# A change to a kernel

A Trainium2 kernel in raw Bass. Each change is traced through the code before it is run; then its result is given, and at the end why.

## The inputs

From the reference program:

~~~python
kernel_name = 'mk_adj_preln_d4_adj_r2_fb45a6'
~~~

The reference program's inputs, by name, type and shape:

~~~text
x: float32 [8, 1024, 128]
adj: int32 [8, 1024, 1024]
L0_gnn_W: float32 [256, 128]
L0_gnn_b: float32 [128]
L1_gnn_W_msg: float32 [128, 128]
L1_gnn_W_upd: float32 [128, 128]
L1_gnn_bias: float32 [128]
L2_gnn_W: float32 [128, 128]
L2_gnn_a: float32 [1, 256]
L3_gnn_W: float32 [128, 128]
L3_gnn_a: float32 [1, 256]
~~~

## The kernel

This version passes the check below. Parts that the changes do not touch are left out, as marked.

~~~python
from contextlib import ExitStack
import numpy as np
import concourse.bass as bass
from concourse import mybir
DT = mybir.dt
ALU = mybir.AluOpType
ACT = mybir.ActivationFunctionType
AX = mybir.AxisListType
B, N, C = 8, 1024, 128
# ... lines 10 to 22 stand in the diff
    x_v = x.rearrange("b (t p) c -> b p t c", p=P)
    out_v = out.rearrange("b (t p) c -> b p t c", p=P)
    adj_v = adj.rearrange("b (t p) m -> b p t m", p=P)
    table = [nc.dram_tensor(f"h0_table{i}", [ROWS, C], f32, kind="Internal").ap() for i in range(2)]
    ctx = ExitStack()
    with ctx:
        def sb(name, shape, dt=f32):
            return ctx.enter_context(nc.sbuf_tensor(name, shape, dt))
        def ps(name, shape, dt=f32):
            return ctx.enter_context(nc.psum_tensor(name, shape, dt))
# ... lines 33 to 46 stand in the diff
        zrow = sb("zrow", [1, C])
        w0_s = sb("w0_s", [P, 2, C])
        w1m_s, w1u_s, w2_s, w3_s = (sb(n, [P, C]) for n in ("w1m_s", "w1u_s", "w2_s", "w3_s"))
        w2t, w3t = sb("w2t", [P, C]), sb("w3t", [P, C])
# ... lines 51 to 83 stand in the diff
        split3 = sb("split3", [P, T, 3], bf16)
# ... lines 85 to 93 stand in the diff
        rsum = sb("rsum", [P, T])
        mean_s = sb("mean_s", [P, C])
        ps_d = ps("ps_d", [P, N])
        ps_z = ps("ps_z", [P, 2, HALF])
        ps_t = [ps(f"ps_t{i}", [P, N], f16) for i in range(2)]
        ps_zb = ps_z[0:6, 1, :].bitcast(bf16)
        s_w = sem("s_w")
        s_iota = sem("s_iota")
# ... lines 102 to 104 left out
        s_wsd = sem("s_wsd")
        s_wsc = sem("s_wsc")
# ... lines 107 to 113 stand in the diff
        s_idx = sem("s_idx")
        s_rows = [sem(f"s_rows{i}") for i in range(2)]
        s_pool = sem("s_pool")
# ... lines 117 to 126 left out
        s_hi, s_rest, s_mid, s_lo = sem("s_hi"), sem("s_rest"), sem("s_mid"), sem("s_lo")
# ... lines 128 to 134 stand in the diff
        s_sp = sem("s_sp")
# ... lines 136 to 139 left out
        s_peak = sem("s_peak")
        s_z = sem("s_z")
# ... lines 142 to 150 left out
        s_chain = sem("s_chain")
        block = ctx.enter_context(nc.Block())
        def over_graphs(eng, lead0, body, last):
            lead0()
            body(0, 0, None)
            with eng.Fori(0, (B - 2) // 2) as k:
                body(2 * k + 1, 1, 2 * k)
                body(2 * k + 2, 0, 2 * k + 1)
            body(B - 1, 1, B - 2)
            last()
        @block.sync
        def _(sp):
            for dst, src in ((w0_s[:, :, :], w0.rearrange("(k p) c -> p k c", p=P)), (w1m_s[:, :], w1m),
                             (w1u_s[:, :], w1u), (w2_s[:, :], w2), (w3_s[:, :], w3)):
                sp.dma_start(dst, src).then_inc(s_w, 16)
            for dst, src in ((a2_s, a2), (a3_s, a3)):
                sp.dma_start(dst[:, :], src.rearrange("a (k c) -> (a c) k", k=2), allow_slow_non_contiguous=True).then_inc(s_w, 16)
# ... lines 168 to 184 stand in the diff
            def lead0():
# ... lines 186 to 243 stand in the diff
            A_.activation(w2t[:, :], ps_d[:, 0:P], ACT.Copy).then_inc(s_wc, 1)
            A_.activation(w3t[:, :], ps_d[:, P:2 * P], ACT.Copy).then_inc(s_wc, 1)
# ... lines 246 to 261 stand in the diff
                act.wait_ge(s_pv, 2 * d + layer - 1)
                A_.activation(vmat[:, :, 0:C], ps_d[:, :].rearrange("p (t c) -> p t c", t=T), ACT.Copy)\
                  .then_inc(s_vm, 1)
            def exps(d, layer, half, m):
                one = layer == 2
# ... lines 267 to 270 left out
                slot = u % 2
                k1, k2 = (-1.0, -SLOPE) if one else (1.0, 1.0)
                act.wait_ge(s_z, zbase + (u + 1 if one else 2 * u + 1))
                A_.activation(e_s[half][:, m, :], ps_z[:, slot if one else 0, :], ACT.Exp, scale=k1,
                              bias=bias1[:, m:m + 1]).then_inc(s_e, 1)
                if not one:
# ... lines 277 to 283 stand in the diff
                    q = half * (T // 2) + n
# ... lines 285 to 327 stand in the diff
            def mark(ins):
                ins.then_inc(s_chain, 1)
                done[0] += 1
            def step(ins):
                mark(ins)
                dve.wait_ge(s_chain, done[0])
            def clear():
# ... lines 335 to 348 stand in the diff
            mark(V.tensor_scalar(mask_neg[:, :], ident[:, :], -MASK_GAIN, None, ALU.mult))
# ... lines 350 to 355 stand in the diff
            def norm(src, dst):
                for t in range(T):
                    mark(V.bn_stats(st[:, t, :], src[:, t, :]))
                dve.wait_ge(s_chain, done[0])
                for t in range(T):
                    mark(V.bn_aggr(mv[:, t, :], st[:, t, :]))
                dve.wait_ge(s_chain, done[0])
                step(V.tensor_scalar(var[:, :], mv[:, :, 1], EPS, None, ALU.add))
                step(V.tensor_scalar(y0[:, :].bitcast(i32), var[:, :].bitcast(i32), -0.5, 1597463007.0, ALU.mult, ALU.add))
                for _ in range(3):
                    step(V.scalar_tensor_tensor(t0[:, :], y0[:, :], -0.5, y0[:, :], ALU.mult, ALU.mult))
                    step(V.tensor_tensor(t0[:, :], t0[:, :], var[:, :], ALU.mult))
                    step(V.scalar_tensor_tensor(y0[:, :], t0[:, :], 1.5, y0[:, :], ALU.add, ALU.mult))
                for t in range(T - 1):
                    mark(V.tensor_scalar(dst[:, t, :], src[:, t, :], mv[:, t, 0:1], y0[:, t:t + 1],
                                         ALU.subtract, ALU.mult))
                t = T - 1
                return V.tensor_scalar(dst[:, t, :], src[:, t, :], mv[:, t, 0:1], y0[:, t:t + 1],
# ... lines 374 to 393 stand in the diff
                dve.wait_ge(s_pt, d + 1)
                V.tensor_copy(pool_t[:, :], ps_z[:, :, :]).then_inc(s_poolt, 1)
# ... lines 396 to 399 left out
                mark(V.scalar_tensor_tensor(x_s[:, :, :], upd[:, :, :], 0.0, x_s[:, :, :], ALU.max, ALU.add))
                dve.wait_ge(s_chain, done[0])
# ... lines 402 to 408 stand in the diff
                dve.wait_ge(s_mid, d + 1)
                V.tensor_tensor(lo[:, :, :], rest[:, :, :], mid[:, :, :], ALU.subtract).then_inc(s_lo, 1)
                dve.wait_ge(s_up, d + 1)
# ... lines 412 to 418 stand in the diff
                for t in range(T):
                    mark(V.scalar_tensor_tensor(upd[:, t, :], ps_z[:, t // 4, (t % 4) * C:(t % 4 + 1) * C],
                                                rdeg[:, t:t + 1], upd[:, t, :], ALU.mult, ALU.add))
                dve.wait_ge(s_chain, done[0])
                step(V.scalar_tensor_tensor(x_s[:, :, :], upd[:, :, :], 0.0, x_s[:, :, :], ALU.max, ALU.add))
            def parts(col, dst, at):
                step(V.tensor_copy(dst[:, :, at], col))
                step(V.tensor_tensor(left[:, :], col, dst[:, :, at], ALU.subtract))
                step(V.tensor_copy(dst[:, :, at + 1], left[:, :]))
                return V.tensor_tensor(dst[:, :, at + 2], left[:, :], dst[:, :, at + 1], ALU.subtract)
# ... lines 429 to 440 stand in the diff
                    step(V.tensor_scalar(left[:, :], att[:, :, C], 0.0, None, ALU.is_equal))
                    step(V.tensor_tensor(rsum[:, :], att[:, :, C], left[:, :], ALU.add))
# ... lines 443 to 452 left out
            def layer2_end(d):
                attended(d, 2)
                V.tensor_scalar(upd[:, :, :], att[:, :, 0:C], 0.0, None, ALU.min).then_inc(s_neg, 1)
# ... lines 456 to 472 stand in the diff
                step(V.tensor_scalar(zmax[:, :], wmax[:, :], -1.0, least[:, 0:1], ALU.add, ALU.add))
                step(V.tensor_tensor(zmax[:, :], zmax[:, :], sd[:, :, 0], ALU.add))
                step(V.scalar_tensor_tensor(peak[:, :], zmax[:, :], SLOPE, zmax[:, :], ALU.mult, ALU.max))
                mark(V.tensor_tensor(ucol[:, :], sd[:, :, 0], peak[:, :], ALU.subtract))
                V.scalar_tensor_tensor(vcol[:, :], sd[:, :, 0], SLOPE, peak[:, :], ALU.mult, ALU.subtract).then_inc(s_peak, 1)
                dve.wait_ge(s_peak, d + 1)
                dve.wait_ge(s_chain, done[0])
                step(parts(ucol[:, :], split6, 0))
                parts(vcol[:, :], split6, 3).then_inc(s_sp, 1)
            def layer3_end(d):
# ... lines 483 to 485 left out
                for t in range(T):
                    i = V.scalar_tensor_tensor(x_s[:, t, :], mean_s[:, :], empty[:, t:t + 1], x_s[:, t, :],
                                               ALU.mult, ALU.add)
                    if t < T - 1:
                        mark(i)
                    else:
# ... lines 492 to 555 stand in the diff
        def _(pe):
            mm = nc.tensor.matmul
            pe.wait_ge(s_w, 16 * 9)
            pe.wait_ge(s_const, 1)
            nc.tensor.transpose(ps_d[:, 0:P], w2_s[:, :], ident[:, :]).then_inc(s_wt, 1)
            nc.tensor.transpose(ps_d[:, P:2 * P], w3_s[:, :], ident[:, :]).then_inc(s_wt, 1)
            pe.wait_ge(s_wc, 2)
            mm(ps_d[:, 0:2], w2t[:, :], a2_s[:, :], start=True, stop=True).then_inc(s_wsd, 1)
            mm(ps_d[:, 2:4], w3_s[:, :], a3_s[:, :], start=True, stop=True).then_inc(s_wsd, 1)
            pe.wait_ge(s_wsc, 2)
            def transposes(src, dst):
                for t in range(T):
                    last = nc.tensor.transpose(dst(t), src[:, t, :], ident[:, :])
                return last
            def to_d(t):
# ... lines 571 to 580 stand in the diff
                for t in range(T):
# ... lines 582 to 595 stand in the diff
                pe.wait_ge(s_htc, 3 * d + layer)
            def project(dst, w):
# ... lines 598 to 612 stand in the diff
                h_transposes(d, layer)
                for t in range(T):
                    mm(ps_z[:, 0, 2 * t:2 * t + 2], h_t[:, t * P:(t + 1) * P], wsd, start=True, stop=True)
                project(to_d, w).then_inc(s_pv, 1)
            def part_rows(value, split, n):
                pe.wait_ge(s_sp, value)
                for t in range(T):
# ... lines 620 to 629 stand in the diff
                    pe.wait_ge(s_em, 32 * d + (layer - 2) * 16 + (half + 1) * T)
                o = 16 * d + (layer - 2) * 8 + q
                if q >= 2:
                    pe.wait_ge(s_oc, o - 1)
                for m in range(T):
# ... lines 635 to 669 stand in the diff
                    sums(d, 3, 1, n)
                pe.wait_ge(s_oc, 16 * d + 15)
# ... lines 672 to 687 stand in the diff
    import concourse.bacc as bacc
# ... lines 689 to 699 left out
~~~

## The check

Each version is built for the chip and then run in the instruction-level simulator with its race detector on. The run must end, and the outputs must be finite and agree with the reference within bounds. A version can fail by a data race, a semaphore race, a deadlock, NaN or inf, wrong values, a read of memory that it has not written, or a refusal by the build. The simulator fills memory that was never written with NaN and refuses most reads of bytes that still belong to an earlier tile.

## Change 1, to the kernel above

~~~diff
--- before.py
+++ after.py
@@ -10,13 +10,19 @@
 P = 128
 T = N // P
 S = 25
-ROUNDS = (S + 7) // 8
+SLOTS = S
+ROUNDS = (SLOTS + 7) // 8
+K8 = 8 * ROUNDS
+MEM = 4
+Q = N // MEM
+PAT = 2 ** MEM
+CODE = 128
 HALF = N // 2
 SLOPE = 0.2
 EPS = 1e-5
 FP8_BIG = 2.0 ** 15
 MASK_GAIN = 2.0 ** 85
-ROWS = N + 1
+ROWS = Q * PAT + 1
 def build(nc, x, adj, w0, b0, w1m, w1u, b1, w2, a2, w3, a3, out):
     f32, f16, bf16, i32, u32, fp8 = DT.float32, DT.float16, DT.bfloat16, DT.int32, DT.uint32, DT.float8e5
     V, A_, G = nc.vector, nc.scalar, nc.gpsimd
@@ -33,14 +39,20 @@
         def sem(name):
             return ctx.enter_context(nc.semaphore(name))
         part_i = sb("part_i", [P, P], i32)
-        col_i = sb("col_i", [P, N], i32)
+        group_i = sb("group_i", [P, Q], i32)
+        member_i = sb("member_i", [P, 32], i32)
         part = sb("part", [P, P])
         ident = sb("ident", [P, P])
         ident16 = sb("ident16", [P, P], f16)
         mask_pos = sb("mask_pos", [P, P], bf16)
         mask_neg = sb("mask_neg", [P, P], bf16)
         identb = sb("identb", [P, P], bf16)
-        desc = sb("desc", [P, N], f16)
+        group = sb("group", [P, Q], f16)
+        member = sb("member", [P, 32])
+        weigh = sb("weigh", [P, 32], f16)
+        weigh_f = sb("weigh_f", [P, 32])
+        first_row = sb("first_row", [P, P], f16)
+        keep = sb("keep", [P, T, K8])
         sel_a = sb("sel_a", [P, P], bf16)
         sel_b = sb("sel_b", [P, P], bf16)
         inv_n = sb("inv_n", [P, P])
@@ -51,33 +63,47 @@
         a2_s, a3_s = sb("a2_s", [P, 2]), sb("a3_s", [P, 2])
         w2sd, w3sd = sb("w2sd", [P, 2]), sb("w3sd", [P, 2])
         b0_s, b1_s = sb("b0_s", [P, C]), sb("b1_s", [P, C])
-        adj_s = [sb(f"adj_s{i}", [P, T, N], f16) for i in range(2)]
-        mask = sb("mask", [P, T, N], fp8)
+        adj_s = sb("adj_s", [P, T, N], f16)
+        adj_l = sb("adj_l", [P, 4, N], f16)
+        adj_t = [sb(f"adj_t{i}", [P, T, N], f16) for i in range(2)]
+        mask = [sb(f"mask{i}", [P, T, N], fp8) for i in range(2)]
         x_lead = sb("x_lead", [P, T, C])
         x_s = sb("x_s", [P, T, C])
-        h0 = [sb(f"h0_{i}", [P, T, C]) for i in range(2)]
-        vals = sb("vals", [P, N], f16)
-        top = sb("top", [P, 8 * ROUNDS], f16)
-        idx = [sb(f"idx{i}", [P, 8 * ROUNDS], u32) for i in range(2)]
-        rows = [sb(f"rows{i}", [P, S, C]) for i in range(2)]
+        h0 = sb("h0", [P, T, C])
+        subsets = [sb(f"subsets{g}", [P, PAT, C]) for g in range(2)]
+        code_s = [sb(f"code_s{i}", [P, Q]) for i in range(2)]
+        code = sb("code", [P, Q])
+        top = sb("top", [P, T, K8])
+        topi = sb("topi", [P, T, K8], i32)
+        cum = sb("cum", [P, T, K8])
+        idx = [sb(f"idx{i}", [P, T, K8], u32) for i in range(2)]
+        rows = [sb(f"rows{i}", [P, SLOTS, C]) for i in range(2)]
         pool = sb("pool", [P, T, C])
-        pool_t = sb("pool_t", [P, N])
         h = sb("h", [P, T, C])
         h_t = sb("h_t", [P, N])
-        upd = sb("upd", [P, T, C])
-        hi, mid, lo = (sb(n, [P, T, C], bf16) for n in ("hi", "mid", "lo"))
-        rest = sb("rest", [P, T, C])
         vmat = sb("vmat", [P, T, C + 1])
         att = sb("att", [P, T, C + 1])
         e_s = [sb(f"e_s{i}", [P, T, HALF]) for i in range(2)]
-        e_two = [sb(f"e_two{i}", [P, HALF]) for i in range(2)]
-        rel = sb("rel", [P, N])
+        e_two = sb("e_two", [P, 2, HALF])
+        rel = e_two[:, :, :].rearrange("p a n -> p (a n)")
+        def in_e(i, k, dt=f32):
+            flat = e_s[i][:, :, :].rearrange("p t n -> p (t n)").bitcast(dt)
+            return flat[:, k * N:(k + 1) * N].rearrange("p (t c) -> p t c", t=T)
+        h0_d = in_e(0, 0)
+        pool_t = in_e(0, 1).rearrange("p t c -> p (t c)")
+        upd = in_e(1, 0)
+        rest = in_e(1, 1)
+        hi, mid, lo = (in_e(1, k, bf16) for k in (4, 5, 6))
+        def in_h(k):
+            flat = h[:, :, :].rearrange("p t c -> p (t c)").bitcast(i32)
+            return flat[:, k * T * K8:(k + 1) * T * K8].rearrange("p (t k) -> p t k", t=T)
+        subset, count, over, less = (in_h(k) for k in range(4))
         st = sb("st", [P, T, 6])
         mv = sb("mv", [P, T, 2])
         y0 = sb("y0", [P, T])
         t0 = sb("t0", [P, T])
         var = sb("var", [P, T])
-        degsum = sb("degsum", [P, T])
+        degsum = [sb(f"degsum{i}", [P, T]) for i in range(2)]
         rdeg = sb("rdeg", [P, T])
         sd = sb("sd", [P, T, 2])
         bias1, bias2 = sb("bias1", [P, T]), sb("bias2", [P, T])
@@ -85,9 +111,7 @@
         split6 = sb("split6", [P, T, 6], bf16)
         left = sb("left", [P, T])
         left2 = sb("left2", [P, T])
-        row_s = sb("row_s", [P, N], bf16)
-        row_r = sb("row_r", [P, N], bf16)
-        row_uv = sb("row_uv", [P, N], bf16)
+        row = sb("row", [P, N], bf16)
         least = sb("least", [P, 1])
         wmax, zmax, peak, ucol, vcol, empty = (sb(n, [P, T]) for n in
                                                ("wmax", "zmax", "peak", "ucol", "vcol", "empty"))
@@ -107,7 +131,14 @@
         s_zero = sem("s_zero")
         s_xl = sem("s_xl")
         s_xs = sem("s_xs")
-        s_adj = [sem(f"s_adj{i}") for i in range(2)]
+        s_adj = sem("s_adj")
+        s_lead = [sem(f"s_lead{i}") for i in range(2)]
+        s_lt = sem("s_lt")
+        s_at = sem("s_at")
+        s_code = sem("s_code")
+        s_codes = sem("s_codes")
+        s_coded = sem("s_coded")
+        s_h0d = sem("s_h0d")
         s_gate = sem("s_gate")
         s_h0 = sem("s_h0")
         s_tab = sem("s_tab")
@@ -128,7 +159,6 @@
         s_upd = sem("s_upd")
         s_msg = sem("s_msg")
         s_x1 = sem("s_x1")
-        s_tr = sem("s_tr")
         s_mask = sem("s_mask")
         s_pv = sem("s_pv")
         s_vm = sem("s_vm")
@@ -168,17 +198,20 @@
             for dst, src in ((b0_s, b0), (b1_s, b1)):
                 sp.dma_start(dst[:, :], src.rearrange("(a c) -> a c", a=1).broadcast_to([P, C])).then_inc(s_w, 16)
             def lead(b):
-                sp.wait_ge(s_h0, b)
-                sp.dma_start(x_lead[:, :, :], x_v[b]).then_inc(s_xl, 16)
+                sp.wait_ge(s_h0, 2 * b)
+                sp.dma_start(x_lead[:, :, :], x[b].rearrange("(p t) c -> p t c", t=T)).then_inc(s_xl, 16)
             def put_table(b, par):
-                sp.wait_ge(s_h0, b + 1)
-                sp.sem_inc(s_gate, 1)
-                if not (isinstance(b, int) and b < 2):
-                    sp.wait_ge(s_pool, T * (b - 1))
-                sp.dma_start(table[par][0:N, :].rearrange("(t p) c -> p t c", p=P), h0[par][:, :, :]).then_inc(s_tab, 16)
-            def dense_in(d):
+                for g in range(2):
+                    sp.wait_ge(s_h0, 2 * b + g + 1)
+                    sp.dma_start(table[par][0:Q * PAT, :].rearrange("(p g r) c -> g p (r c)", g=2, r=PAT)[g],
+                                 subsets[g][:, :, :]).then_inc(s_tab, 16)
+            def dense_in(d, par):
                 sp.wait_ge(s_out, 16 * d + 16)
                 sp.dma_start(x_s[:, :, :], x_v[d]).then_inc(s_xs, 16)
+                sp.wait_ge(s_tab, 32 * d + 32)
+                single = table[par][0:Q * PAT, :].rearrange("(t a r) c -> r a t c", a=P // MEM, r=PAT)
+                for m in range(MEM):
+                    sp.dma_start(h0_d[m:P:MEM], single[PAT // 2 >> m]).then_inc(s_h0d, 16)
             def dense_out(d):
                 sp.wait_ge(s_y, d + 1)
                 sp.dma_start(out_v[d], x_s[:, :, :]).then_inc(s_out, 16)
@@ -186,58 +219,75 @@
                 sp.sem_inc(s_out, 16)
                 sp.wait_ge(s_const, 1)
                 for i in range(2):
-                    sp.dma_start(table[i][N:ROWS, :], zrow[:, :]).then_inc(s_zero, 16)
+                    sp.dma_start(table[i][Q * PAT:ROWS, :], zrow[:, :]).then_inc(s_zero, 16)
                 lead(0)
                 put_table(0, 0)
             def body(b, par, d):
                 if d is not None:
-                    dense_in(d)
+                    dense_in(d, 1 - par)
                 if not (isinstance(b, int) and b == B - 1):
                     lead(b + 1)
                     put_table(b + 1, 1 - par)
                 if d is not None:
                     dense_out(d)
             def last():
-                dense_in(B - 1)
+                dense_in(B - 1, 1)
                 dense_out(B - 1)
             over_graphs(sp, lead0, body, last)
             sp.wait_ge(s_out, 16 * B + 16)
         @block.gpsimd
         def _(gp):
             G.iota(part_i[:, :], [[0, P]], base=0, channel_multiplier=1).then_inc(s_iota, 1)
-            G.iota(col_i[:, :], [[-1, N]], base=N, channel_multiplier=0).then_inc(s_iota, 1)
+            G.iota(group_i[:, :], [[-CODE, Q]], base=CODE * Q, channel_multiplier=0).then_inc(s_iota, 1)
+            G.iota(member_i[:, :], [[-MEM, 32]], base=0, channel_multiplier=1).then_inc(s_iota, 1)
             G.memset(ident[:, :], 0.0).then_inc(s_iota, 1)
-            gp.wait_ge(s_iota, 3)
+            gp.wait_ge(s_iota, 4)
             G.affine_select(out=ident[:, :], in_=ident[:, :], compare_op=ALU.not_equal, fill=1.0, base=0,
                             pattern=[[-1, P]], channel_multiplier=1).then_inc(s_iota, 1)
             def gate():
                 gp.sem_inc(s_gate, 1)
-            def load_adj(b, par):
-                gp.dma_start(adj_s[par][:, :, :], adj_v[b]).then_inc(s_adj[par], 16)
-            def gather(b, b_par, t):
+            def load_pair(b, i):
+                gp.dma_start(adj_l[:, i % 2 * 2:i % 2 * 2 + 2, :], adj_v[b][:, 2 * i:2 * i + 2, :])\
+                  .then_inc(s_lead[i % 2], 16)
+            def gather(b, par, t):
                 slot = t % 2
-                gp.wait_ge(s_idx, T * b + t + 1)
                 if not (isinstance(b, int) and T * b + t < 2):
                     gp.wait_ge(s_pool, T * b + t - 1)
+                    gate()
+                for r in range(SLOTS):
+                    gp.indirect_dma_start(rows[slot][:, r, :], None, table[par],
+                                          bass.IndirectOffsetOnAxis(ap=idx[par][:, t, r:r + 1], axis=0))\
+                      .then_inc(s_rows[slot], 16)
+            def pairs(b, i):
+                if not (isinstance(b, int) and b == 0 and i < 2):
+                    gp.wait_ge(s_lt, T * b + 2 * i - 2)
+                    gate()
+                load_pair(b, i)
+            def body(b, par, d):
+                more = not (isinstance(b, int) and b == B - 1)
+                if d is not None:
+                    gp.wait_ge(s_peak, d)
+                    gate()
+                    gp.dma_start(adj_s[:, :, :], adj_v[d]).then_inc(s_adj, 16)
+                if more:
+                    pairs(b + 1, 0)
+                    pairs(b + 1, 1)
+                gp.wait_ge(s_tab, 32 * b + 32)
                 gate()
-                for r in range(S):
-                    gp.indirect_dma_start(rows[slot][:, r, :], None, table[b_par],
-                                          bass.IndirectOffsetOnAxis(ap=idx[slot][:, r:r + 1], axis=0))\
-                      .then_inc(s_rows[slot], 16)
-            def body(b, par, d):
-                gp.wait_ge(s_tab, 16 * b + 16)
+                gp.wait_ge(s_idx, b + 1)
                 gate()
                 for t in range(T):
                     gather(b, par, t)
-                    if t == T - 2 and not (isinstance(b, int) and b == B - 1):
-                        if d is not None:
-                            gp.wait_ge(s_peak, d + 1)
-                            gate()
-                        load_adj(b + 1, 1 - par)
+                    if more and t in (1, 2):
+                        pairs(b + 1, t + 1)
             def lead0():
-                load_adj(0, 0)
                 gp.wait_ge(s_zero, 32)
-            over_graphs(gp, lead0, body, lambda: None)
+                for i in range(4):
+                    pairs(0, i)
+            def last():
+                gp.wait_ge(s_peak, B - 1)
+                gp.dma_start(adj_s[:, :, :], adj_v[B - 1]).then_inc(s_adj, 16)
+            over_graphs(gp, lead0, body, last)
         @block.scalar
         def _(act):
             act.wait_ge(s_wt, 2)
@@ -246,16 +296,28 @@
             act.wait_ge(s_wsd, 2)
             A_.activation(w2sd[:, :], ps_d[:, 0:2], ACT.Copy).then_inc(s_wsc, 1)
             A_.activation(w3sd[:, :], ps_d[:, 2:4], ACT.Copy).then_inc(s_wsc, 1)
-            def masks(d):
+            def lead_tile(b, par, k):
+                if k < T:
+                    act.wait_ge(s_lt, T * b + k + 1)
+                    A_.activation(adj_t[par][:, :, k * P:(k + 1) * P],
+                                  ps_t[k % 2][:, :].rearrange("p (j n) -> p j n", j=T), ACT.Copy).then_inc(s_at, 1)
+                if k > 0:
+                    act.wait_ge(s_code, T * b + k)
+                    if k > 2:
+                        act.sem_inc(s_gate, 1)
+                        act.wait_ge(s_coded, T * b + k - 2)
+                    A_.activation(code_s[(k - 1) % 2][:, :], ps_t[(k - 1) % 2][:, :].bitcast(f32)[:, Q:2 * Q],
+                                  ACT.Copy).then_inc(s_codes, 1)
+            def masks(b, par):
+                act.wait_ge(s_at, T * b + T)
+                act.sem_inc(s_gate, 1)
                 for m in range(T):
-                    act.wait_ge(s_tr, T * d + m + 1)
-                    act.sem_inc(s_gate, 1)
-                    A_.activation(mask[:, m, :], ps_t[m % 2][:, :], ACT.Copy, scale=FP8_BIG, bias=-FP8_BIG, saturate=False,
-                                  accum_out=degsum[:, m:m + 1]).then_inc(s_mask, 1)
+                    A_.activation(mask[par][:, m, :], adj_t[par][:, m, :], ACT.Copy, scale=FP8_BIG, bias=-FP8_BIG,
+                                  saturate=False, accum_out=degsum[par][:, m:m + 1]).then_inc(s_mask, 1)
             def relu_t(d, layer):
                 act.wait_ge(s_ht, 3 * d + layer)
                 A_.activation(h_t[:, :], ps_d[:, :], ACT.Relu).then_inc(s_htc, 1)
-            def rows_of(n, value, row, count):
+            def rows_of(n, value):
                 act.wait_ge(s_spt, value)
                 A_.activation(row[0:n, :], ps_zb[0:n, :], ACT.Copy).then_inc(s_row, 1)
             def vmats(d, layer):
@@ -277,7 +339,7 @@
                     act.wait_ge(s_z, zbase + 2 * u + 2)
                 if u >= 2:
                     act.wait_ge(s_em, tile - 1)
-                A_.activation(e_two[slot][:, :], ps_z[:, slot if one else 1, :], ACT.Exp, scale=k2,
+                A_.activation(e_two[:, slot, :], ps_z[:, slot if one else 1, :], ACT.Exp, scale=k2,
                               bias=bias2[:, m:m + 1]).then_inc(s_e, 1)
             def sums(d, layer, half):
                 for n in range(T // 2):
@@ -285,43 +347,58 @@
                     act.wait_ge(s_o, 16 * d + (layer - 2) * 8 + q + 1)
                     A_.activation(att[:, q, :], ps_d[:, (q % 2) * HALF:(q % 2) * HALF + C + 1], ACT.Copy)\
                       .then_inc(s_oc, 1)
-            def attention(d, layer):
+            def attention(d, layer, b, par):
                 for m in range(T):
                     exps(d, layer, 0, m)
+                    if m in (1, 5) and b is not None and (layer == 2 or m < 6):
+                        lead_tile(b, par, (2 if layer == 2 else 6) + m // 4)
                 for m in range(T):
                     exps(d, layer, 1, m)
+                    if b is not None and (m == 1 or m == 5 and layer == 2):
+                        lead_tile(b, par, (4 if layer == 2 else 8) + m // 4)
                     if m % 2 == 1:
                         n = m // 2
                         act.wait_ge(s_o, 16 * d + (layer - 2) * 8 + n + 1)
                         A_.activation(att[:, n, :], ps_d[:, (n % 2) * HALF:(n % 2) * HALF + C + 1], ACT.Copy)\
                           .then_inc(s_oc, 1)
                 sums(d, layer, 1)
-            def dense(d):
+            def dense(d, b, par):
                 act.wait_ge(s_pt, d + 1)
                 A_.activation(h_t[:, :], ps_d[:, :], ACT.Copy).then_inc(s_h0t, 1)
-                masks(d)
+                if b is not None:
+                    lead_tile(b, par, 0)
                 relu_t(d, 1)
                 act.wait_ge(s_hm, d + 1)
                 A_.activation(hi[:, :, :], ps_z[:, :, :], ACT.Copy).then_inc(s_hi, 1)
                 act.wait_ge(s_rest, d + 1)
                 A_.activation(mid[:, :, :], rest[:, :, :], ACT.Copy).then_inc(s_mid, 1)
+                if b is not None:
+                    lead_tile(b, par, 1)
                 relu_t(d, 2)
                 vmats(d, 2)
-                rows_of(3, 3 * d + 1, row_s, 3)
-                attention(d, 2)
+                rows_of(3, 3 * d + 1)
+                attention(d, 2, b, par)
                 act.wait_ge(s_neg, d + 1)
                 A_.activation(upd[:, :, :], upd[:, :, :], ACT.Exp).then_inc(s_exp, 1)
                 relu_t(d, 3)
                 vmats(d, 3)
-                rows_of(3, 3 * d + 2, row_r, 3)
-                rows_of(6, 3 * d + 3, row_uv, 6)
-                attention(d, 3)
+                rows_of(3, 3 * d + 2)
+                rows_of(6, 3 * d + 3)
+                attention(d, 3, b, par)
                 act.wait_ge(s_mean, d + 1)
                 A_.activation(mean_s[:, :], ps_d[:, 0:C], ACT.Copy).then_inc(s_meanc, 1)
             def body(b, par, d):
+                masks(b, par)
+                more = not (isinstance(b, int) and b == B - 1)
                 if d is not None:
-                    dense(d)
-            over_graphs(act, lambda: None, body, lambda: dense(B - 1))
+                    dense(d, b + 1 if more else None, 1 - par)
+                else:
+                    for k in range(T + 1):
+                        lead_tile(b + 1, 1 - par, k)
+            def lead0():
+                for k in range(T + 1):
+                    lead_tile(0, 0, k)
+            over_graphs(act, lead0, body, lambda: dense(B - 1, None, None))
         @block.vector
         def _(dve):
             done = [0]
@@ -335,14 +412,18 @@
                 dve.wait_ge(s_chain, done[0])
                 dve.sem_clear(s_chain)
                 done[0] = 0
-            dve.wait_ge(s_iota, 4)
+            dve.wait_ge(s_iota, 5)
             mark(V.memset(zrow[:, :], 0.0))
             mark(V.memset(inv_n[:, :], 1.0 / N))
             mark(V.memset(vmat[:, :, C:C + 1], 1.0))
-            for row in (row_s, row_r, row_uv):
-                mark(V.memset(row[:, :], 0.0))
+            mark(V.memset(row[:, :], 0.0))
             mark(V.tensor_copy(part[:, :], part_i[:, :]))
-            mark(V.tensor_copy(desc[:, :], col_i[:, :]))
+            mark(V.tensor_copy(group[:, :], group_i[:, :]))
+            mark(V.tensor_copy(member[:, :], member_i[:, :]))
+            mark(V.memset(keep[:, :, 0:1], 0.0))
+            mark(V.memset(keep[:, :, 1:K8], 1.0))
+            for g in range(2):
+                mark(V.memset(subsets[g][:, 0, :], 0.0))
             mark(V.tensor_copy(ident16[:, :], ident[:, :]))
             mark(V.tensor_copy(identb[:, :], ident[:, :]))
             mark(V.tensor_scalar(mask_pos[:, :], ident[:, :], MASK_GAIN, None, ALU.mult))
@@ -350,6 +431,12 @@
             dve.wait_ge(s_chain, done[0])
             mark(V.tensor_scalar(sel_a[:, :], part[:, :], 3.0, None, ALU.is_lt))
             step(V.tensor_scalar(sel_b[:, :], part[:, :], 3.0, None, ALU.is_ge))
+            mark(V.tensor_scalar(first_row[:, :], part[:, :], 1.0, None, ALU.is_lt))
+            step(V.tensor_scalar(weigh_f[:, :], member[:, :], 0.0, 24.0, ALU.is_equal, ALU.mult))
+            for m in range(1, MEM):
+                step(V.tensor_scalar(weigh[:, :], member[:, :], float(m), 16.0 + (PAT // 2 >> m), ALU.is_equal, ALU.mult))
+                step(V.tensor_tensor(weigh_f[:, :], weigh_f[:, :], weigh[:, :], ALU.add))
+            step(V.tensor_copy(weigh[:, :], weigh_f[:, :]))
             step(V.scalar_tensor_tensor(sel_b[:, :], part[:, :], 6.0, sel_b[:, :], ALU.is_lt, ALU.mult))
             V.memset(left[:, :], 0.0).then_inc(s_const, 1)
             dve.wait_ge(s_w, 16 * 9)
@@ -374,20 +461,45 @@
                                        ALU.subtract, ALU.mult)
             def lead(b, par):
                 dve.wait_ge(s_xl, 16 * b + 16)
-                step(norm(x_lead, h0[par]))
-                V.tensor_scalar(h0[par][:, :, :], h0[par][:, :, :], 0.0, None, ALU.max).then_inc(s_h0, 1)
-            def indices(b, par, t):
-                if t == 0:
-                    dve.wait_ge(s_adj[par], (b // 2 + 1) * 16 if isinstance(b, int) else (b - par) * 8 + 16)
-                dve.wait_ge(s_rows[t % 2], 16 * S * (T // 2 * b + t // 2))
-                step(V.tensor_tensor(vals[:, :], adj_s[par][:, t, :], desc[:, :], ALU.mult))
+                step(norm(x_lead, h0))
+                if not (isinstance(b, int) and b == 0):
+                    dve.wait_ge(s_tab, 32 * b)
+                for g in range(2):
+                    sub = subsets[g]
+                    for m in range(MEM):
+                        mark(V.tensor_scalar(sub[:, PAT // 2 >> m, :], h0[:, MEM * g + m, :], 0.0, None, ALU.max))
+                    dve.wait_ge(s_chain, done[0])
+                    step(V.tensor_tensor(sub[:, 3, :], sub[:, 1, :], sub[:, 2, :], ALU.max))
+                    step(V.tensor_tensor(sub[:, 5:8, :], sub[:, 1:4, :], sub[:, 4:5, :].broadcast_to([P, 3, C]), ALU.max))
+                    V.tensor_tensor(sub[:, 9:16, :], sub[:, 1:8, :], sub[:, 8:9, :].broadcast_to([P, 7, C]), ALU.max)\
+                     .then_inc(s_h0, 1)
+            def tops(b, t):
+                dve.wait_ge(s_codes, T * b + t + 1)
+                V.scalar_tensor_tensor(code[:, :], ps_t[t % 2][:, :].bitcast(f32)[:, 0:Q], 0.0, code_s[t % 2][:, :],
+                                       ALU.is_gt, ALU.mult).then_inc(s_coded, 1)
+                dve.wait_ge(s_coded, T * b + t + 1)
+                dve.sem_inc(s_gate, 1)
                 for r in range(ROUNDS):
-                    step(V.max(top[:, 8 * r:8 * r + 8], vals[:, :]))
+                    step(V.max(top[:, t, 8 * r:8 * r + 8], code[:, :]))
                     if r < ROUNDS - 1:
-                        step(V.match_replace(vals[:, :], top[:, 8 * r:8 * r + 8], vals[:, :], 0.0))
-                V.tensor_scalar(idx[t % 2][:, :], top[:, :], -1.0, float(N), ALU.mult, ALU.add).then_inc(s_idx, 1)
+                        step(V.match_replace(code[:, :], top[:, t, 8 * r:8 * r + 8], code[:, :], 0.0))
+            def indices(b, par):
+                step(V.tensor_copy(topi[:, :, :], top[:, :, :]))
+                mark(V.tensor_scalar(subset[:, :, :], topi[:, :, :], PAT - 1, None, ALU.bitwise_and))
+                step(V.tensor_scalar(count[:, :, :], topi[:, :, :], 4, 7, ALU.arith_shift_right, ALU.bitwise_and))
+                mark(V.tensor_scalar(topi[:, :, :], topi[:, :, :], 3, 0xFFF0, ALU.arith_shift_right, ALU.bitwise_and))
+                step(V.tensor_tensor_scan(cum[:, :, :].rearrange("p t k -> p (t k)"), keep[:, :, :].rearrange("p t k -> p (t k)"),
+                                          count[:, :, :].rearrange("p t k -> p (t k)"), 0.0, ALU.mult, ALU.add))
+                for i in range(1, MEM + 1):
+                    step(V.tensor_scalar(over[:, :, :], cum[:, :, :], float(S + i), None, ALU.is_ge))
+                    step(V.tensor_tensor(less[:, :, :], subset[:, :, :], over[:, :, :], ALU.subtract))
+                    step(V.tensor_tensor(subset[:, :, :], subset[:, :, :], less[:, :, :], ALU.bitwise_and))
+                step(V.tensor_scalar(topi[:, :, :], topi[:, :, :], -1.0, float(Q * PAT), ALU.mult, ALU.add))
+                if not (isinstance(b, int) and b < 2):
+                    dve.wait_ge(s_pool, T * (b - 1))
+                V.tensor_tensor(idx[par][:, :, :], topi[:, :, :], subset[:, :, :], ALU.add).then_inc(s_idx, 1)
             def pooled(b, t):
-                dve.wait_ge(s_rows[t % 2], 16 * S * (T // 2 * b + t // 2 + 1))
+                dve.wait_ge(s_rows[t % 2], 16 * SLOTS * (T // 2 * b + t // 2 + 1))
                 V.tensor_reduce(pool[:, t, :], rows[t % 2][:, :, :].rearrange("p r c -> p c r"), AX.X, ALU.max)\
                  .then_inc(s_pool, 1)
             def layer0(d):
@@ -402,7 +514,7 @@
             def normed(d, layer):
                 norm(x_s, h).then_inc(s_h, 1)
                 dve.wait_ge(s_chain, done[0])
-            def layer1(d):
+            def layer1(d, par):
                 dve.wait_ge(s_hi, d + 1)
                 V.tensor_tensor(rest[:, :, :], ps_z[:, :, :].rearrange("p a (t c) -> p (a t) c", t=T // 2), hi[:, :, :],
                                 ALU.subtract).then_inc(s_rest, 1)
@@ -412,7 +524,7 @@
                 step(V.tensor_tensor(upd[:, :, :], ps_d[:, :].rearrange("p (t c) -> p t c", t=T),
                                      b1_s[:, None, :].broadcast_to([P, T, C]), ALU.add))
                 dve.wait_ge(s_mask, T * d + T)
-                step(V.tensor_scalar(rdeg[:, :], degsum[:, :], 1.0 / FP8_BIG, float(N), ALU.mult, ALU.add))
+                step(V.tensor_scalar(rdeg[:, :], degsum[par][:, :], 1.0 / FP8_BIG, float(N), ALU.mult, ALU.add))
                 step(V.tensor_scalar(rdeg[:, :], rdeg[:, :], 1.0, None, ALU.max))
                 step(V.reciprocal(rdeg[:, :], rdeg[:, :]))
                 dve.wait_ge(s_msg, d + 1)
@@ -429,12 +541,14 @@
             def logits(d, layer):
                 dve.wait_ge(s_pv, 2 * d + layer - 1)
                 step(V.tensor_copy(sd[:, :, :], ps_z[:, 0, 0:2 * T].rearrange("p (t k) -> p t k", k=2)))
-            def combine(d, layer):
+            def combine(d, layer, b):
                 for u in range(2 * T):
                     half, m = u // T, u % T
                     dve.wait_ge(s_e, 64 * d + (layer - 2) * 32 + 2 * u + 2)
-                    V.tensor_tensor(e_s[half][:, m, :], e_s[half][:, m, :], e_two[u % 2][:, :],
+                    V.tensor_tensor(e_s[half][:, m, :], e_s[half][:, m, :], e_two[:, u % 2, :],
                                     ALU.min if layer == 2 else ALU.max).then_inc(s_em, 1)
+                    if b is not None and u % 4 == 1 and (layer == 2 or u < 12):
+                        tops(b, (1 if layer == 2 else 5) + u // 4)
             def attended(d, layer):
                 dve.wait_ge(s_oc, 16 * d + (layer - 1) * 8)
                 if layer == 2:
@@ -456,17 +570,18 @@
                 dve.wait_ge(s_exp, d + 1)
                 step(V.scalar_tensor_tensor(upd[:, :, :], att[:, :, 0:C], 0.0, upd[:, :, :], ALU.max, ALU.add))
                 step(V.scalar_tensor_tensor(x_s[:, :, :], upd[:, :, :], -1.0, x_s[:, :, :], ALU.add, ALU.add))
-            def layer3_peaks(d, par):
+            def layer3_peaks(d):
                 logits(d, 3)
                 mark(V.tensor_copy(bias1[:, :], sd[:, :, 1]))
                 mark(V.tensor_scalar(bias2[:, :], sd[:, :, 1], SLOPE, None, ALU.mult))
                 parts(sd[:, :, 1], split3, 0).then_inc(s_sp, 1)
                 dve.wait_ge(s_rb, d + 1)
                 step(V.tensor_reduce(least[:, :], ps_d[:, :], AX.X, ALU.min))
-                step(V.tensor_scalar(rel[:, :], ps_d[:, :], least[:, 0:1], 1.0, ALU.subtract, ALU.add))
-                for t in range(T):
-                    mark(V.tensor_tensor_reduce(out=e_s[t // 4][:, 2 * (t % 4):2 * (t % 4) + 2, :], in0=adj_s[par][:, t, :],
-                                                in1=rel[:, :], scale=1.0, scalar=0.0, op0=ALU.mult,
+                step(V.tensor_scalar(rel, ps_d[:, :], least[:, 0:1], 1.0, ALU.subtract, ALU.add))
+                dve.wait_ge(s_adj, 16 * d + 16)
+                for t in range(T):
+                    mark(V.tensor_tensor_reduce(out=e_s[t // 4][:, 2 * (t % 4):2 * (t % 4) + 2, :], in0=adj_s[:, t, :],
+                                                in1=rel, scale=1.0, scalar=0.0, op0=ALU.mult,
                                                 op1=ALU.max, accum_out=wmax[:, t:t + 1]))
                 dve.wait_ge(s_chain, done[0])
                 mark(V.tensor_scalar(empty[:, :], wmax[:, :], 0.5, None, ALU.is_lt))
@@ -492,64 +607,58 @@
                         i.then_inc(s_y, 1)
                 dve.wait_ge(s_chain, done[0])
             def body(b, par, d):
-                last = isinstance(b, int) and b == B - 1
+                more = not (isinstance(b, int) and b == B - 1)
+                nxt = b + 1 if more else None
                 if d is None:
                     for t in range(T):
-                        if t >= 2:
-                            pooled(b, t - 2)
-                            indices(b, par, t)
-                    pooled(b, T - 2)
+                        tops(nxt, t)
+                        if t >= 3:
+                            pooled(b, t - 3)
+                    pooled(b, T - 3)
                 else:
                     layer0(d)
                     normed(d, 1)
-                    layer1(d)
+                    layer1(d, 1 - par)
+                    if more:
+                        tops(nxt, 0)
                     pooled(b, 0)
-                    indices(b, par, 2)
                     normed(d, 2)
                     pooled(b, 1)
-                    indices(b, par, 3)
                     layer2_logits(d)
-                    combine(d, 2)
+                    combine(d, 2, nxt)
                     pooled(b, 2)
-                    indices(b, par, 4)
                     layer2_end(d)
                     normed(d, 3)
                     pooled(b, 3)
-                    indices(b, par, 5)
-                    layer3_peaks(d, 1 - par)
+                    layer3_peaks(d)
                     pooled(b, 4)
-                    indices(b, par, 6)
-                    combine(d, 3)
+                    combine(d, 3, nxt)
                     pooled(b, 5)
-                    indices(b, par, 7)
                     layer3_end(d)
-                    pooled(b, 6)
-                if not last:
-                    lead(b + 1, 1 - par)
-                    indices_lead(b + 1, 1 - par, 0)
+                if more:
+                    indices(nxt, 1 - par)
+                    lead(nxt, 1 - par)
+                pooled(b, T - 2)
                 pooled(b, T - 1)
-                if not last:
-                    indices(b + 1, 1 - par, 1)
                 clear()
-            def indices_lead(b, par, t):
-                indices(b, par, t)
             def lead0():
+                for t in range(T):
+                    tops(0, t)
+                indices(0, 0)
                 lead(0, 0)
-                indices(0, 0, 0)
-                indices(0, 0, 1)
                 clear()
             def finish():
                 d = B - 1
                 layer0(d)
                 normed(d, 1)
-                layer1(d)
+                layer1(d, 1)
                 normed(d, 2)
                 layer2_logits(d)
-                combine(d, 2)
+                combine(d, 2, None)
                 layer2_end(d)
                 normed(d, 3)
-                layer3_peaks(d, 1)
-                combine(d, 3)
+                layer3_peaks(d)
+                combine(d, 3, None)
                 layer3_end(d)
             over_graphs(dve, lead0, body, finish)
         @block.tensor
@@ -571,10 +680,34 @@
                 return ps_d[:, t * P:(t + 1) * P]
             def to_z(t):
                 return ps_z[:, t // 4, (t % 4) * P:(t % 4 + 1) * P]
+            def lead_tile(b, par, k):
+                if k < T:
+                    if k % 2 == 0:
+                        i = k // 2
+                        pe.wait_ge(s_lead[i % 2], 32 * b + 16 * (i // 2) + 16)
+                    if not (isinstance(b, int) and T * b + k < 2):
+                        pe.wait_ge(s_coded, T * b + k - 1)
+                    for j in range(T):
+                        last = nc.tensor.transpose(ps_t[k % 2][:, j * P:(j + 1) * P],
+                                                   adj_l[:, k % 4, j * P:(j + 1) * P], ident16[:, :])
+                    last.then_inc(s_lt, 1)
+                if k > 0:
+                    n = k - 1
+                    codes = ps_t[n % 2][:, :].bitcast(f32)
+                    pe.wait_ge(s_at, T * b + n + 1)
+                    for j in range(T):
+                        at = adj_t[par][:, j, n * P:(n + 1) * P]
+                        mm(codes[:, 32 * j:32 * j + 32], at, weigh[:, :], start=True, stop=True)
+                    for j in range(T):
+                        at = adj_t[par][:, j, n * P:(n + 1) * P]
+                        mm(codes[:, Q + 32 * j:Q + 32 * j + 32], at, weigh[:, :], start=True, stop=False)
+                        last = mm(codes[:, Q + 32 * j:Q + 32 * j + 32], first_row[:, :], group[:, 32 * j:32 * j + 32],
+                                  start=False, stop=True)
+                    last.then_inc(s_code, 1)
             def layer0(d, par):
                 pe.wait_ge(s_pool, T * d + T)
-                pe.wait_ge(s_h0, d + 1)
-                transposes(h0[par], to_d)
+                pe.wait_ge(s_h0d, 64 * d + 64)
+                transposes(h0_d, to_d)
                 transposes(pool, to_z).then_inc(s_pt, 1)
                 pe.wait_ge(s_h0t, d + 1)
                 pe.wait_ge(s_poolt, d + 1)
@@ -582,14 +715,6 @@
                     mm(to_d(t), h_t[:, t * P:(t + 1) * P], w0_s[:, 0, :], start=True, stop=False)
                     last = mm(to_d(t), pool_t[:, t * P:(t + 1) * P], w0_s[:, 1, :], start=False, stop=True)
                 last.then_inc(s_p0, 1)
-            def masks(d, par):
-                for m in range(T):
-                    if m >= 2:
-                        pe.wait_ge(s_mask, T * d + m - 1)
-                    for n in range(T):
-                        last = nc.tensor.transpose(ps_t[m % 2][:, n * P:(n + 1) * P],
-                                                   adj_s[par][:, n, m * P:(m + 1) * P], ident16[:, :])
-                    last.then_inc(s_tr, 1)
             def h_transposes(d, layer):
                 pe.wait_ge(s_h, 3 * d + layer)
                 transposes(h, to_d).then_inc(s_ht, 1)
@@ -598,15 +723,16 @@
                 for t in range(T):
                     last = mm(dst(t), h_t[:, t * P:(t + 1) * P], w, start=True, stop=True)
                 return last
-            def layer1(d, par):
+            def layer1(d):
                 h_transposes(d, 1)
                 project(to_z, w1m_s[:, :]).then_inc(s_hm, 1)
                 project(to_d, w1u_s[:, :]).then_inc(s_up, 1)
+                pe.wait_ge(s_adj, 16 * d + 16)
                 pe.wait_ge(s_lo, d + 1)
                 for j in range(T):
                     for i in range(T):
                         for k, part_k in enumerate((hi, mid, lo)):
-                            last = mm(to_z(j), adj_s[par][:, i, j * P:(j + 1) * P], part_k[:, i, :],
+                            last = mm(to_z(j), adj_s[:, i, j * P:(j + 1) * P], part_k[:, i, :],
                                       start=(i == 0 and k == 0), stop=(i == T - 1 and k == 2))
                 last.then_inc(s_msg, 1)
             def attention_in(d, layer, w, wsd):
@@ -620,10 +746,10 @@
                     last = nc.tensor.transpose(ps_zb[0:n, t * P:(t + 1) * P], split[:, t, 0:n], identb[:, :])
                 last.then_inc(s_spt, 1)
                 pe.wait_ge(s_row, value)
-            def unit(slot, gain, sel, row, half, m):
+            def unit(par, slot, gain, sel, row, half, m):
                 at = slice(half * HALF, (half + 1) * HALF)
                 mm(ps_z[:, slot, :], sel[:, :], row[:, at], start=True, stop=False)
-                mm(ps_z[:, slot, :], gain[:, :], mask[:, m, at], start=False, stop=True).then_inc(s_z, 1)
+                mm(ps_z[:, slot, :], gain[:, :], mask[par][:, m, at], start=False, stop=True).then_inc(s_z, 1)
             def sums(d, layer, half, n):
                 q = half * (T // 2) + n
                 if n == 0:
@@ -635,35 +761,39 @@
                     last = mm(ps_d[:, (q % 2) * HALF:(q % 2) * HALF + C + 1], e_s[half][:, m, n * P:(n + 1) * P],
                               vmat[:, m, :], start=(m == 0), stop=(m == T - 1))
                 last.then_inc(s_o, 1)
-            def layer2(d):
+            def layer2(d, par, b):
                 attention_in(d, 2, w2_s[:, :], w2sd[:, :])
                 part_rows(3 * d + 1, split3, 3)
                 pe.wait_ge(s_vm, 2 * d + 1)
                 for u in range(2 * T):
                     if u >= 2:
                         pe.wait_ge(s_e, 64 * d + 2 * (u - 1))
-                    unit(u % 2, mask_neg, sel_a, row_s, u // T, u % T)
+                    unit(par, u % 2, mask_neg, sel_a, row, u // T, u % T)
+                    if b is not None and u % 4 == 1:
+                        lead_tile(b, par, 2 + u // 4)
                     if u >= T + 1 and u % 2 == 1:
                         sums(d, 2, 0, (u - T) // 2)
                 for n in range(T // 2):
                     sums(d, 2, 1, n)
-            def layer3(d):
+            def layer3(d, par, b):
                 attention_in(d, 3, w3t[:, :], w3sd[:, :])
                 part_rows(3 * d + 2, split3, 3)
                 pe.wait_ge(s_vm, 2 * d + 2)
                 for half in range(2):
                     last = mm(ps_d[:, half * HALF:(half + 1) * HALF], sel_a[:, :],
-                              row_r[:, half * HALF:(half + 1) * HALF], start=True, stop=True)
+                              row[:, half * HALF:(half + 1) * HALF], start=True, stop=True)
                 last.then_inc(s_rb, 1)
                 part_rows(3 * d + 3, split6, 6)
                 for u in range(2 * T):
                     e = 64 * d + 32 + 2 * u
                     if u >= 1:
                         pe.wait_ge(s_e, e - 1)
-                    unit(0, mask_pos, sel_a, row_uv, u // T, u % T)
+                    unit(par, 0, mask_pos, sel_a, row, u // T, u % T)
                     if u >= 1:
                         pe.wait_ge(s_e, e)
-                    unit(1, mask_pos, sel_b, row_uv, u // T, u % T)
+                    unit(par, 1, mask_pos, sel_b, row, u // T, u % T)
+                    if b is not None and u % 4 == 1 and u < 12:
+                        lead_tile(b, par, 6 + u // 4)
                     if u >= T + 1 and u % 2 == 1:
                         sums(d, 3, 0, (u - T) // 2)
                 for n in range(T // 2):
@@ -672,16 +802,26 @@
                 for m in range(T):
                     last = mm(ps_d[:, 0:C], inv_n[:, :], vmat[:, m, 0:C], start=(m == 0), stop=(m == T - 1))
                 last.then_inc(s_mean, 1)
-            def dense(d, par):
+            def dense(d, par, b):
                 layer0(d, par)
-                masks(d, par)
-                layer1(d, par)
-                layer2(d)
-                layer3(d)
+                if b is not None:
+                    lead_tile(b, par, 0)
+                layer1(d)
+                if b is not None:
+                    lead_tile(b, par, 1)
+                layer2(d, par, b)
+                layer3(d, par, b)
             def body(b, par, d):
+                more = not (isinstance(b, int) and b == B - 1)
                 if d is not None:
-                    dense(d, 1 - par)
-            over_graphs(pe, lambda: None, body, lambda: dense(B - 1, 1))
+                    dense(d, 1 - par, b + 1 if more else None)
+                else:
+                    for k in range(T + 1):
+                        lead_tile(b + 1, 1 - par, k)
+            def lead0():
+                for k in range(T + 1):
+                    lead_tile(0, 0, k)
+            over_graphs(pe, lead0, body, lambda: dense(B - 1, 1, None))
 _INS = ["x", "adj", "L0_gnn_W", "L0_gnn_b", "L1_gnn_W_msg", "L1_gnn_W_upd", "L1_gnn_bias", "L2_gnn_W",
         "L2_gnn_a", "L3_gnn_W", "L3_gnn_a"]
 def kernel(**inputs):
~~~

### Trace

1. Hunks in order.
- Constants: MEM=4, Q=256, PAT=16, K8=32, ROWS=4097.
- Iota and weight tiles (`group`, `member`, `weigh`, `first_row`, `keep`).
- Buffers: single `adj_s`; `adj_l`, double `adj_t`, `mask` and `degsum`; `subsets`, `code`, `topi`. `h0_d`, `pool_t`, `upd`, `rest`, `hi/mid/lo` become views of `e_s`; `subset..less` views of `h`; `rel` a view of `e_two`; one `row`.
- Semaphores: `s_adj`, `s_lead`, `s_lt`, `s_at`, `s_code`, `s_codes`, `s_coded`, `s_h0d`; `s_tr` goes.
- SP: table of subset maxima, `h0_d` reload.
- GpSimd: pair loads, gathers with all indices of a graph.
- ACT, DVE, PE: `lead_tile`, `tops`, `indices`, `masks` from `adj_t`.

2. Space, bytes per partition.
- Constants, weights and biases through `b1_s`: 12512.
- `adj_s` 16384, `adj_l` 8192, `adj_t` 32768, `mask` 16384: 86240.
- `x_lead`, `x_s`, `h0` 12288; `subsets` 16384; `code_s`+`code` 3072; `top`,`topi`,`cum` 3072; `idx` 2048: 123104.
- `rows` 25600; `pool`,`h`,`h_t` 12288; `vmat`,`att` 8256; `e_s` 32768; `e_two` 4096: 206112.
- Small tiles, `row`, `mean_s`: about 3570, giving about 209.7 thousand.
The Trainium skill's page "SBUF — State Buffer" gives about 208 KiB usable, 212992. It fits with about 3 KB left. PSUM: `ps_d` 2 banks, `ps_z` 2, `ps_t` 2; six of eight.

3. Does the encoding hold? `member` = p - 4a; weights 24, 20, 18, 17. A group sum is 16*count + subset, at most 79, below 128. `group` = 128*(256-g), at most 32768, exact in f16. `first_row` is 1 on partition 0 only, so the second matmul adds `group[0]` once. The code is at most 32847, exact in f32.

4. Do the `start=True` matmuls in one bank destroy each other? "PSUM — Partial Sum Buffer" in the Trainium skill says the flag clears bits, not data. For each j the pair `start=True, stop=False` then `start=False` is adjacent, so no other start lies between them. The finished columns 0..255 keep their data. Closed.

5. Decode. `(topi >> 3) & 0xFFF0` is 16*(256-g); 4096 minus it is 16g. An exhausted entry is 0, gives row 4096, and that is the zero row (`Q * PAT:ROWS`). `keep` is zero at k=0, so the scan restarts per tile. With cum=27 in a group of three, i=1,2 fire and drop the two lowest bits; bit 8 is member 0, so the last neighbours go. A later group has excess at least its count and drops to subset 0, memset to zero. subset 0 with over 1: 0 & -1 = 0. The first 25 nonempty groups hold at least 25 members, so 25 slots suffice. Each dependent pair is separated by `step`; `topi` is rewritten only after the step on `count`.

6. Table layout. Lead loads node 8p+t; subset g,m takes t=4g+m, group 2p+g. `(p g r)` gives row (2p+g)*16+r, matching 16*group+r. The reload uses `(t a r)`: group 32t+a, r=8>>m, partition 4a+m, node 128t+4a+m. That is `(t p)` order. The destination steps four partitions in dim 0, which the DMA rule permits. The put pairs a `[128, 2048]` view with `[128, 16, 128]`: equal counts and order; whether the DMA builder demands equal shapes is not shown.

7. Subset maxima: rows 8,4,2,1 first, then 3 = max(1,2), 5:8 from 1:4 with 4, 9:16 from 1:8 with 8. All are stepped before reading. `s_h0` rises by two per graph; SP waits `2 * b + g + 1`. Reuse waits `s_tab` 32b, the full count of all earlier puts.

8. Can a table be overwritten while read? In body b, `dense_in(b-1)` reads table[1-par] and `put_table(b+1)` writes it. The put needs `s_h0` from `lead(b+1)` on DVE, which follows dense d, whose PE waited `s_h0d` 64d+64 (four DMAs of 16). Gathers of d ended before DVE's `pooled(d,7)`. Ordered.

9. `ps_t` handoff, tile n. PE transposes, `s_lt`; ACT copies, `s_at`; PE writes codes after `s_at` 8b+n+1; ACT reads the upper half, `s_codes`; DVE reads the lower half, `s_coded`; PE tile n+2 waits `s_coded` 8b+n+1. Never two engines on a bank. `code_s` reuse at k=1,2 has no direct wait: at k=1 ACT waits `s_code` 8b+1, issued after PE waited `s_coded` 8b. k=2 follows; k=3 waits 8b+1. Closed.

10. Positions in dense. Layer 2: PE at u=1,5,9,13 does k=2..5; ACT at half 0 m=1,5 and half 1 m=1,5 gives 2,3,4,5; DVE tops 1..4. Layer 3: PE 6,7,8; ACT 6,7,8; DVE 5,6,7. PE k=4 at u=9 needs `s_coded` 8b+3, tops(2) at u=5, fed by ACT k=3. No cycle.

11. Pair loads. Pair 2 waits `s_lt` 8b'+2 after gather 1, pair 3 waits 8b'+4 after gather 2. Gather 2 needs pooled 0, issued by DVE before `combine`. In body 0, pooled(0,0) follows tops(1,3), which needs PE k=4 and pair 2, loaded after gather 1 only. Then gather 2, pair 3 before tops(1,5). Start: pairs 0,1 unconditional. Same-semaphore loads never overlap: pair 2 follows use of pair 0.

12. Index reuse: `idx[par]` waits `s_pool` 8(b-1), all of b-2 pooled. `adj_s` for d waits `s_peak` d, and PE's layer 1 reads precede that. `last` waits 7 = B-1. Good.

13. Aliases. `h0_d`, `pool_t` are `e_s[0]` elements 0..2047; SP writes after `s_out` 16d+16, past `layer3_end`. `upd` 0..1023, `rest` 1024..2047, bf16 k=4,5,6 covers 2048..3583 of `e_s[1]`; ACT's half-1 exps come after layer 1 is consumed. Layer 2's `upd` is written after `attended`. `rel` is read before `s_sp`, which gates layer 3's exps. `h` scratch follows layer 3's transposes.

14. `row`: rows 3..5 stay finite from the previous graph and meet zeros in `sel_a`; the initial memset covers graph 0. `rows_of(6)` waits `s_spt` 3d+3, after the in-order PE matmuls of `s_rb`.

15. Parity: d and b+1 share 1-par, so `mask[par]` for d and `adj_t[par]` for b+1 agree. `masks(b)` reads `adj_t[par]` one body before its overwrite, after `s_at` 8b+8. `mask[par]` of b-2 was last read before ACT's `s_mean` wait. `degsum` content is unchanged: `adj_t[:, m, :]` equals the old transpose.

16. Startup: `s_iota` has three iotas and a memset, so 4, then 5 with `affine_select`. `weigh` is stepped before `s_const`.

17. Weighing. No ordering or arithmetic fault was found. What remains is builder acceptance: mixed shift and mask immediates, and the put's shapes. The riskiest access is the reuse of `code_s` and `ps_t` across graphs, closed by `pe.wait_ge(s_coded, T * b + k - 1)`. The forecast is a pass.

Verdict before the run: it passes the check (chance of passing: 77 in 100).

### Result

The version passed the check.

## Why change 1 passed

A near version failed with a data race:

~~~text
PsumBankConflict: PSUM bank conflict (core 0): PE WRITE(ps_t0) and the earlier Activation READ(ps_t0) both use PSUM bank 4, partitions 0-31, and nothing orders them: the earlier instruction is Activation instruction #19 and engine PE is only synchronized with Activation instructions through #18.
Prior Instruction I-2879 : ACT Activation wait:S[s_coded]>=5 out=[dt.float32@code_s0_set:[[256, 128], [1, 256]]] in=[dt.float32@ps_t0_set+256:[[512, 128], [1, 256]], 0, 1, 0] func=ActivationFunctionType.Copy  update:S[s_codes]++1
[cut]
~~~

From that version to this one:

~~~diff
--- before.py
+++ after.py
@@ -613,6 +613,7 @@
                     for t in range(T):
                         tops(nxt, t)
-                    for t in range(T - 2):
-                        pooled(b, t)
+                        if t >= 3:
+                            pooled(b, t - 3)
+                    pooled(b, T - 3)
                 else:
                     layer0(d)
@@ -685,5 +686,5 @@
                         i = k // 2
                         pe.wait_ge(s_lead[i % 2], 32 * b + 16 * (i // 2) + 16)
-                    if k >= 2:
+                    if not (isinstance(b, int) and T * b + k < 2):
                         pe.wait_ge(s_coded, T * b + k - 1)
                     for j in range(T):
~~~

The easiest place to break is the reuse of `ps_t[0]` when the lead pipeline passes from one graph to the next. The near version guarded PE's wait with `if k >= 2:`, so tiles 0 and 1 of every graph were transposed with no wait on `s_coded`. Its message names an Activation with `wait:S[s_coded]>=5` writing `code_s0`: that is `T * b + k - 2` at b=0, k=7, the code copy of tile 6 out of `ps_t[0]`. Counting Activation instructions (four for weights, one at k=0, two per later k) gives #19 for it and #18 for the `adj_t` copy of tile 7. PE had waited only for that one, through `s_at` 8. The writer is then likely the k=0 transpose of graph 1.

Here `if not (isinstance(b, int) and T * b + k < 2):` skips only the first two tiles of graph 0. Graph 1, k=0 waits `s_coded` 7, which DVE reaches after `s_codes` 7, the increment of that same Activation.

The other differing lines close a likely deadlock (not run). With every `tops` before any `pooled`, `tops(nxt, 5)` needs PE k=6 and pair 3, loaded after gather 2, which waits `s_pool` 1. `pooled(b, t - 3)` at t=3 supplies it. Both rules come from the code; the bank conflict also from the message.

On a chip. No chip run of this version is shown, and a pass in the simulator leaves that open.

The trace in hindsight. The forecast was right. Step 9 decided it, with `s_coded` 8b+n+1 for tile n+2, and step 17 named the exact wait that the near version lacked across graphs. Step 11 closed the pair-load order that the near version likely also had wrong (not run). The recount of the space sum (209684 bytes against about 208 KiB), the code maximum 32847, the pipeline positions and the semaphore values agrees with the code. Step 6 left open whether the put's differing shapes are accepted, and step 17 left open the mixed shift and mask immediates; the pass settles both for this build and simulator.

To carry over. When a two-slot PSUM pipeline runs on from one graph to the next, check that the slot-reuse wait is skipped only for the very first tiles of the whole run, by evaluating it at tile 0 of the second graph. When loads sit between gathers on one queue, check that the consumer frees gather slots before it needs those loads.
